# A change to a kernel

A Trainium2 kernel in raw Bass. Each change is traced through the code before it is run; then its result is given, and at the end why.

## The inputs

The reference program's inputs, by name, type and shape:

~~~text
L0_attn_a_x: float32 [2, 1024, 512]
L0_attn_a_w_qkv: float32 [1536, 512]
L0_attn_a_w_out: float32 [512, 512]
L0_attn_b_in_proj_w: float32 [2320, 512]
L0_attn_b_conv_w: float32 [1280, 1, 4]
L0_attn_b_conv_b: float32 [1280]
L0_attn_b_A_log: float32 [16]
L0_attn_b_D: float32 [16]
L0_attn_b_dt_bias: float32 [16]
L0_attn_b_norm_w: float32 [1024]
L0_attn_b_out_proj_w: float32 [512, 1024]
L0_ffn_gate_w: float32 [8, 512]
L0_ffn_w1: float32 [8, 704, 512]
L0_ffn_w2: float32 [8, 512, 352]
~~~

## The kernel

This version passes the check below. Parts that the changes do not touch are left out, as marked.

~~~python
from contextlib import ExitStack, contextmanager
import concourse.bass as bass
from concourse import mybir
F32 = mybir.dt.float32
BF16 = mybir.dt.bfloat16
F32R = mybir.dt.float32r
I32 = mybir.dt.int32
U32 = mybir.dt.uint32
ALU = mybir.AluOpType
ACT = mybir.ActivationFunctionType
AX = mybir.AxisListType
P = 128
BATCH, SEQ, D = 2, 1024, 512
ROWS = BATCH * SEQ
TILES = ROWS // P
TURNS = TILES // 2
TURNS_PER_BATCH = TURNS // BATCH
KD = D // P
# ... lines 19 to 23 left out
EXPERTS, TOPK, INTER = 8, 2, 352
KI = -(-INTER // P)
LAST_I = INTER - (KI - 1) * P
SLOTS = (TOPK * ROWS + EXPERTS * (P - 1)) // P
# ... lines 28 to 33 stand in the diff
CB = XBC // P
KY = INNER // P
WIN_COLS = 2 * INNER + 2 * STATE + MHEADS
class Chain:
    def __init__(self, eng, sem, turn=0, per_turn=0):
        self.eng, self.sem, self.turn, self.per_turn, self.n = eng, sem, turn, per_turn, 0
    def __call__(self, ins):
        self.n += 1
        ins.then_inc(self.sem, 1)
        self.eng.wait_ge(self.sem, self.turn * self.per_turn + self.n)
    def end(self):
        assert self.n == self.per_turn, self.n
def after(eng, sem, n):
    if not isinstance(n, int) or n > 0:
        eng.wait_ge(sem, n)
def cut(arena, at, *shape):
    n = 1
    for s in shape:
        n *= s
    v = arena[:, at:at + n]
    if len(shape) == 2:
        v = v.rearrange("p (a b) -> p a b", b=shape[1])
    if len(shape) == 3:
        v = v.rearrange("p (a b c) -> p a b c", b=shape[1], c=shape[2])
    return v, at + n
# ... lines 59 to 64 left out
def stage_semaphores(nc, tag):
    taken = []
    def sem(name):
        taken.append(nc.alloc_semaphore(name=f"{tag}_{name}"))
        return taken[-1]
# ... lines 70 to 72 left out
class Core:
    def __init__(self, nc, ctx):
        self.nc, self.ctx = nc, ctx
        self.bank = [ctx.enter_context(nc.psum_tensor(f"bank{i}", [P, 512], F32)) for i in range(8)]
# ... lines 77 to 90 left out
        self.halves = sb("halves", [P, 2, INNER], F32R)
        self.before = sb("before", [P, P], BF16)
# ... lines 93 to 98 left out
        self.gate = sb("gate", [P, KD, EXPERTS])
        self.logits = sb("logits", [P, TILES, EXPERTS])
        self.keep = sb("keep", [P, TURNS_PER_BATCH])
        left = (nc.sbuf_bytes_remaining - 64) // 4 // 8 * 8
# ... lines 103 to 119 stand in the diff
        self.xn_out = xn_rows[0:ROWS].rearrange("(t p) d -> t p d", p=P)
        self.xn, rows_at = cut(core.arena, rows_at, D)
        self.xnT, _ = cut(core.arena, rows_at, KD, P)
        self.st, at = cut(core.arena, at, 6)
        self.mv, at = cut(core.arena, at, 2)
        self.var_eps, at = cut(core.arena, at, 1)
        self.rstd, at = cut(core.arena, at, 1)
        self.end = at
# ... lines 128 to 130 left out
    def statistics(self, dve, link, x):
# ... lines 132 to 134 left out
        self.nc.vector.tensor_scalar(self.var_eps, self.mv[:, 1:2], EPS, None, ALU.add).then_inc(self.var_ready, 1)
# ... lines 136 to 145 left out
    def store(self, sp, n):
        sp.wait_ge(self.xn_ready, n + 1)
        where = slice(n, n + 1) if isinstance(n, int) else bass.ds(n, 1)
        sp.dma_start(self.xn_out[where].rearrange("a p d -> p a d"), self.xn.unsqueeze(1)).then_inc(self.stored, 16)
# ... lines 150 to 159 left out
    def product(self, pe, n, bank):
        pe.wait_ge(self.xnT_ready, n + 1)
        for k in range(KD):
            last = self.nc.tensor.matmul(bank[:, 0:EXPERTS], self.xnT[:, k], self.core.gate[:, k],
                                         start=(k == 0), stop=(k == KD - 1))
        last.then_inc(self.made, 1)
# ... lines 166 to 171 left out
def rounded(core, name, at, *shape, dt=F32R):
    n = 1
    for s in shape:
        n *= s
    v = core.nc.alloc_sbuf_tensor_at(name, [P, n], dt, offset=core.arena_offset + 4 * at).ap()
    return cut(v, 0, *shape)[0]
PASSES = ((0, 0), (1, 0), (0, 1))
def make_constants(core, spare_rows, w_qkv):
    nc = core.nc
    with stage_semaphores(nc, "const") as sem, ExitStack() as ctx:
# ... lines 182 to 232 left out
        def _(sp):
# ... lines 234 to 236 left out
            sp.wait_ge(zeroed, 16 * len(spare_rows))
# ... lines 238 to 244 stand in the diff
    x, at = cut(arena, at, 2, D)
    xn, at = cut(arena, at, D)
    xnT, at = cut(arena, at, KD, P)
    q, at = cut(arena, at, 2, KD, P)
    k_keys, at = cut(arena, at, KD, 2 * P)
    v, at = cut(arena, at, 2, D)
    probs, at = cut(arena, at, 2, 2 * HG, 2 * P)
    probsT, at = cut(arena, at, 2, 4, P)
    oT, at = cut(arena, at, KD, P)
    xo, at = cut(arena, at, D)
# ... lines 255 to 260 left out
    xres, at = cut(arena, at, 2, D)
    even_mask, at = cut(arena, at, P)
    even_mask = even_mask.bitcast(BF16)
    st, at = cut(arena, at, 6)
    mv, at = cut(arena, at, 2)
    var_eps, at = cut(arena, at, 1)
    rstd, at = cut(arena, at, 1)
    nmax, at = cut(arena, at, HEADS)
# ... lines 269 to 280 stand in the diff
        x_turned, xnT_ready = sem("x_turned"), sem("xnT_ready")
# ... lines 282 to 289 left out
        scored = Scoring(core, sem, xn_rows, scored_at, scored_at + 2 * D)
# ... lines 291 to 293 left out
        def _(sp):
            for par in range(2):
                sp.dma_start(x[:, par], x_in[par]).then_inc(x_loaded[par], 16)
            for par in range(2):
# ... lines 298 to 306 stand in the diff
            def load(t, par):
                sp.wait_ge(xn_ready, t - 1)
                sp.dma_start(x[:, par:par + 1], x_in[one(t)].rearrange("a p d -> p a d")).then_inc(x_loaded[par], 16)
            def load_again(t, par):
                sp.dma_start(xres[:, par:par + 1], x_in[one(t)].rearrange("a p d -> p a d"))\
# ... lines 312 to 332 stand in the diff
            def norm_power(n):
                pool.wait_ge(var_ready, n + 1)
                nc.gpsimd.tensor_tensor(rstd, var_eps, core.mhalf[:], ALU.pow).then_inc(rstd_ready, 1)
            def split(whole, parts, done, count):
                nc.gpsimd.tensor_copy(parts[0], whole).then_inc(done, 1)
                pool.wait_ge(done, count + 1)
                nc.gpsimd.tensor_tensor(parts[1], whole, parts[0], ALU.subtract).then_inc(done, 1)
# ... lines 340 to 354 left out
            def step(t, before, front=True, load=True):
                if before:
                    split_values(t - 1)
                if front:
                    split_rows(t + 1)
                weights_out(t, 2)
                if load:
                    norm_power(t + 2)
                weights_out(t, 3)
                if front:
                    weights_out(t + 1, 0)
                if before:
                    scored.power(pool, t - 1)
                if front:
                    weights_out(t + 1, 1)
# ... lines 370 to 384 left out
        def _(dve):
# ... lines 386 to 426 left out
            def add_input(t, par, turn):
                dve.wait_ge(again_loaded[par], 16 * turn + 16)
                dve.wait_ge(out_made, t + 1)
# ... lines 430 to 446 stand in the diff
                        pick_mask(turn_next)
                    scores_out(t + 1, 0, 1 - par, turn_next)
                if not first:
                    add_input(t - 1, 1 - par, turn if par else turn - 1)
                if front:
                    sums_out(t + 1, 0)
                if not first:
                    dve.wait_ge(added, t)
                    scored.statistics(dve, link, xo)
                if front:
# ... lines 457 to 462 stand in the diff
            normalise(0, 0)
# ... lines 464 to 493 left out
        def _(act):
# ... lines 495 to 510 left out
            def new_values_out(n, par):
                act.wait_ge(v_made, n + 1)
                after(act, pv_made, 4 * n)
                nc.scalar.activation(v[:, par], proj[:], ACT.Copy).then_inc(v_ready, 1)
# ... lines 515 to 522 left out
            def probs_out(t, g):
                for half, b in enumerate(turn_banks):
                    act.wait_ge(probs_turned, 8 * t + 2 * g + half + 1)
                    act.wait_ge(pv_made, 4 * t + g)
                    nc.scalar.activation(probsT[:, half], by_chunk(b[:]), ACT.Copy).then_inc(probsT_act, 1)
            def o_out(t):
# ... lines 529 to 537 stand in the diff
                probs_out(t, 1)
# ... lines 539 to 544 stand in the diff
                probs_out(t, 3)
                if front:
                    exponentials(t + 1, 0)
                    exponentials(t + 1, 1)
                o_out(t)
                if front:
                    new_values_out(t + 1, 1 - par)
# ... lines 552 to 570 stand in the diff
        def _(pe):
# ... lines 572 to 642 left out
            def step(t, par, first=False, front=True):
                begun = not (isinstance(t, int) and t < 2)
                turn_probs(t, 0)
                if begun:
                    pe.wait_ge(v_ready, t + 1)
                    scored.turn(pe, t - 2, proj)
                scores(t, 1, par)
                values(t, 0)
                if front:
                    turn_rows(t + 1)
                turn_probs(t, 1)
                if front:
                    queries(t + 1)
                if begun:
                    pe.wait_ge(max_ready, 4 * t + 4)
                    scored.product(pe, t - 2, small)
                values(t, 1)
                if front:
                    keys(t + 1)
                turn_probs(t, 2)
                if front:
                    scores(t + 1, 0, 1 - par)
                values(t, 2)
                turn_probs(t, 3)
                if not first:
                    if front:
                        pe.wait_ge(k_ready, t + 2)
                    else:
                        pe.wait_ge(scored.xnT_ready, t - 1)
                    output(t - 1)
                values(t, 3)
                if front:
                    new_values(t + 1)
# ... lines 676 to 683 left out
            pe.wait_ge(gate_in, 16)
# ... lines 685 to 695 left out
            scored.product(pe, TILES - 2, small)
# ... lines 697 to 720 stand in the diff
    best, at = cut(arena, at, T, 8)
    which, at = cut(arena, at, T, 8)
    which_f, at = cut(arena, at, T, K)
    chosen, at = cut(arena, at, K, T * E)
    both, at = cut(arena, at, (T + 1) * E)
    both = both.bitcast(BF16)[:, 0:(T + 1) * E].rearrange("p (t e) -> p t e", e=E)
    gap, at = cut(arena, at, T)
    gap_exp, at = cut(arena, at, T)
    den, at = cut(arena, at, T)
    w, at = cut(arena, at, K, T)
    need, at = cut(arena, at, E)
    need_i, at = cut(arena, at, E)
    slots_i, at = cut(arena, at, E)
    slots, at = cut(arena, at, E)
    end, at = cut(arena, at, E)
    start, at = cut(arena, at, E)
    place, at = cut(arena, at, T * E)
    picked, at = cut(arena, at, K, T * E)
    entry, at = cut(arena, at, K * T)
    entry_i, at = cut(arena, at, K * T)
    slot_i, at = cut(arena, at, K * T)
    spot_i, at = cut(arena, at, K * T)
    slot, at = cut(arena, at, K * T)
    spot, at = cut(arena, at, K * T)
    at_spot, at = cut(arena, at, K * T, P)
    by_slot, at = cut(arena, at, 3, K * T, SLOTS)
    empty, at = cut(arena, at, SLOTS)
# ... lines 748 to 753 stand in the diff
    tables_ready, lists_made = sem("tables"), sem("lists")
# ... lines 755 to 762 stand in the diff
            for t in range(T):
# ... lines 764 to 768 left out
            nc.vector.tensor_tensor(gap, best[:, :, 1], best[:, :, 0], ALU.subtract).then_inc(gap_ready, 1)
# ... lines 770 to 800 left out
            for k in range(K):
                part = slice(k * T, (k + 1) * T)
# ... lines 803 to 806 left out
                nc.vector.tensor_tensor(by_slot[:, 0, part], by_slot[:, 2, part], spread(core.rowid[:], 2, SLOTS),
                                        ALU.mult)
                nc.vector.tensor_tensor(by_slot[:, 1, part], by_slot[:, 2, part], spread(w[:, k], 2, SLOTS),
                                        ALU.mult).then_inc(tables_ready, 1)
            link(nc.vector.tensor_tensor(past, spread(core.count[:, 0:SLOTS], 2, E), spread(end, 1, SLOTS), ALU.is_ge))
# ... lines 812 to 817 stand in the diff
                                                op0=ALU.mult, op1=ALU.add))
            link(nc.vector.tensor_copy(index, index_f))
            link(nc.vector.tensor_copy(weight, bank[1][:, SLOTS:2 * SLOTS]))
        @block.scalar
        def _(act):
# ... lines 823 to 825 left out
        def _(pe):
# ... lines 827 to 833 left out
            for j in range(K * T):
                if j % T == 0:
                    pe.wait_ge(tables_ready, j // T + 1)
# ... lines 837 to 859 stand in the diff
    gate_made, mixer_in = sem("gate_made"), sem("mixer_in")
# ... lines 861 to 870 stand in the diff
                after(pool, rows_turned, s - 1)
                nc.gpsimd.nop(nofuse=True)
                nc.gpsimd.tensor_copy(from_rows[:, par:par + 1], index[:, bass.ds(s, 1)]).then_inc(picked, 1)
# ... lines 874 to 879 left out
            def add(s, par):
                nc.gpsimd.tensor_copy(to_rows[:, par:par + 1], index[:, bass.ds(s, 1)]).then_inc(placed, 1)
# ... lines 882 to 900 left out
            pool.wait_ge(added, 16 * SLOTS)
        @block.scalar
        def _(act):
# ... lines 904 to 910 stand in the diff
                nc.scalar.activation(silu[:, par], bank[1 + 2 * par][:, 0:INTER], ACT.Silu).then_inc(silu_ready, 1)
            def result(s, par):
# ... lines 913 to 919 stand in the diff
            turned(0, 0)
            turned(1, 1)
            gated(0, 0)
            for par in range(2):
                step(par, par)
            with act.Fori(1, loops) as i:
# ... lines 926 to 933 stand in the diff
            def product(s, par):
                dve.wait_ge(silu_ready, s + 1)
                dve.wait_ge(up_made, s + 1)
                nc.vector.nop(nofuse=True)
# ... lines 938 to 953 stand in the diff
            with dve.Fori(1, loops) as i:
# ... lines 955 to 1027 stand in the diff
    blocks = [slice(b * BLK, (b + 1) * BLK) for b in range(2)]
    raw = core.w_in_raw
    w_parts = (rounded(core, "w_in_high", 0, KD, WIN_COLS), rounded(core, "w_in_rest", KD * WIN_COLS, KD, WIN_COLS))
    at = 2 * KD * WIN_COLS
    w_out, at = cut(arena, at, KY, D)
    taps, at = cut(arena, at, CB, TAPS)
    tap_bias, at = cut(arena, at, CB)
    norm, at = cut(arena, at, KY)
    a_row, at = cut(arena, at, H)
    d_row, at = cut(arena, at, H)
    dtb_row, at = cut(arena, at, H)
    x, at = cut(arena, at, 2, D)
    xres, at = cut(arena, at, D)
    xn, at = cut(arena, at, 2, D)
    x_parts = [core.halves[:, part].rearrange("p (k r) -> p k r", k=KD) for part in range(2)]
    cin, at = cut(arena, at, CB, halo + PAIR)
    conv = []
    for slot in range(3):
        c, at = cut(arena, at, 2, PAIR)
# ... lines 1047 to 1049 left out
        c, at = cut(arena, at, CB, PAIR)
        xc.append(c)
    state, at = cut(arena, at, INNER)
    mid, at = cut(arena, at, INNER)
    scored_rows_at = at
    yT, at = cut(arena, at, KY, P)
    held, at = cut(arena, at, 2 * P + BLK + 4 * H)
    cb, at = cut(arena, at, BLK)
    pick, at = cut(arena, at, H // 2, BLK)
    a_pair, at = cut(arena, at, 2, H)
    da_wide, at = cut(arena, at, 4, P)
    st, at = cut(arena, at, 2, 6)
    mv, at = cut(arena, at, 2, 2)
    var_eps, at = cut(arena, at, 2)
    rstd, at = cut(arena, at, 2)
    u, at = cut(arena, at, 2 * H)
    mag, at = cut(arena, at, 2 * H)
    e_mag, at = cut(arena, at, 2 * H)
    ratio, at = cut(arena, at, 2 * H)
    ratio2, at = cut(arena, at, 2 * H)
    series, at = cut(arena, at, 2 * H)
    dt, at = cut(arena, at, 2, 2 * H)
    exps, at = cut(arena, at, 4 * H)
    kept, at = cut(arena, at, H)
    squares, at = cut(arena, at, 1)
    mean_eps, at = cut(arena, at, 1)
    rinv, at = cut(arena, at, 1)
    warm, at = cut(arena, at, 1)
# ... lines 1078 to 1094 left out
    unit_banks = (bank[0], bank[1], bank[0], bank[1], bank[0])
    columns = [slice(INNER + XBC - PAIR, WIN_COLS)]
# ... lines 1097 to 1103 stand in the diff
        chains = [sem("chain_first"), sem("chain_loop"), sem("chain_last")]
        cleared, a_exp, a_ready = sem("cleared"), sem("a_exp"), sem("a_ready")
# ... lines 1106 to 1108 left out
        halo_ready, z_made, z_ready = sem("halo_ready"), sem("z_made"), sem("z_ready")
# ... lines 1110 to 1122 left out
        scored = Scoring(core, sem, xn_rows, scored_rows_at, scored_at)
# ... lines 1124 to 1139 left out
        def _(sp):
            def one(t):
                return slice(t, t + 1) if isinstance(t, int) else bass.ds(t, 1)
            def store(t):
                sp.wait_ge(added, t + 1)
                sp.dma_start(x_out[one(t)].rearrange("a p d -> p a d"), xo.unsqueeze(1)).then_inc(stored, 16)
            def load(t, par):
                sp.dma_start(x[:, par:par + 1], x_in[one(t)].rearrange("a p d -> p a d")).then_inc(x_loaded[par], 16)
            def load_again(t):
                sp.dma_start(xres.unsqueeze(1), x_in[one(t)].rearrange("a p d -> p a d")).then_inc(again_loaded, 16)
# ... lines 1150 to 1173 left out
            turn(0, first=True)
# ... lines 1175 to 1187 stand in the diff
            nc.gpsimd.memset(state, 0.0).then_inc(cleared, 1)
            nc.gpsimd.memset(pick, 0.0).then_inc(cleared, 1)
            pool.wait_ge(cleared, 3)
            for b, rows in enumerate(blocks):
                nc.gpsimd.affine_select(out=pick[rows], in_=pick[rows], compare_op=ALU.not_equal, fill=1.0,
                                        base=-b * (H // 2), pattern=[[-1, H // 2], [0, BLK]], channel_multiplier=1)\
                    .then_inc(cleared, 1)
                pool.wait_ge(cleared, 4 + b)
# ... lines 1196 to 1202 left out
            def step(t, par, before, front):
                pool.wait_ge(exps_ready, t + 1)
                pool.wait_ge(xdt_ready, t + 1)
                after(pool, st_made, 4 * t)
                after(pool, squares_ready, t)
                nc.gpsimd.tensor_tensor(by_head(xlast), by_head(xdt), spread(exps[:, H:2 * H], 2, MHD), ALU.mult)\
                    .then_inc(xlast_ready, 1)
                if front and par == 0:
                    norm_power(t + 2, 0)
                    norm_power(t + 3, 1)
                if before:
                    mean_power(t - 1)
                pool.wait_ge(kept_ready, t + 1)
                after(pool, state_ready, 2 * t)
                after(pool, yo_made, 2 * t)
                nc.gpsimd.tensor_tensor(by_head(mid), by_head(state), spread(kept, 2, MHD), ALU.mult)\
                    .then_inc(mid_decayed, 1)
                after(pool, y_ready, t)
                pool.wait_ge(xs_ready, 2 * t + 2)
                nc.gpsimd.tensor_tensor(by_head(xskip), by_head(xs), spread(d_row, 2, MHD), ALU.mult)\
                    .then_inc(xskip_ready, 1)
                pool.wait_ge(mid_ready, 2 * t + 2)
                pool.wait_ge(mid_decayed, t + 1)
                nc.gpsimd.tensor_tensor(by_head(state), by_head(mid), spread(exps[:, 3 * H:4 * H], 2, MHD), ALU.mult)\
                    .then_inc(state_decayed, 1)
                if before:
                    scored.power(pool, t - 1)
# ... lines 1230 to 1640 left out
        def _(pe):
# ... lines 1642 to 1826 left out
            pe.wait_ge(cleared, 5)
# ... lines 1828 to 1834 left out
def hybrid_block(nc, x, w_qkv, w_out, in_w, conv_w, conv_b, a_log, d_skip, dt_bias, norm_w, out_w, gate, w1, w2, w2_tail, out):
    def tiles(rows):
        return rows[0:ROWS].rearrange("(t p) d -> t p d", p=P)
    with ExitStack() as ctx:
# ... lines 1839 to 1850 stand in the diff
def kernel(**inputs):
# ... lines 1852 to 1856 left out
    w1, w2 = a["L0_ffn_w1"], a["L0_ffn_w2"]
    n_e, two_i, d = w1.shape
    inner = w2.shape[2]
    whole = inner // 128 * 128
    w1 = w1.transpose(2, 0, 1).reshape(d // 128, 128, n_e, two_i).transpose(1, 2, 0, 3).reshape(128, n_e, -1)
    w2 = w2.transpose(2, 0, 1)
# ... lines 1863 to 1882 left out
    for name, v in laid.items():
        v = _np.ascontiguousarray(v)
        arrays[f"in_{name}_dram"] = v
        args.append(nc.dram_tensor(f"in_{name}_dram", v.shape, _mybir.dt.from_np(v.dtype), kind="ExternalInput").ap())
    rows = laid["x"].shape[0]
    args.append(nc.dram_tensor("out_dram", (rows + 128, d), _mybir.dt.float32, kind="ExternalOutput").ap())
# ... lines 1889 to 1891 left out
~~~

## The check

Each version is built for the chip and then run in the instruction-level simulator with its race detector on. The run must end, and the outputs must be finite and agree with the reference within bounds. A version can fail by a data race, a semaphore race, a deadlock, NaN or inf, wrong values, a read of memory that it has not written, or a refusal by the build. The simulator fills memory that was never written with NaN and refuses most reads of bytes that still belong to an earlier tile.

## Change 1, to the kernel above

~~~diff
--- before.py
+++ after.py
@@ -28,6 +28,8 @@
 SPARE = P
 W1E = KD * 2 * INTER
 W2E = KI * D
+WE = W1E + W2E
+RING = 4
 INNER, STATE, MHEADS, MHD, TAPS = 1024, 128, 16, 64, 4
 BLK = 64
 XBC = INNER + 2 * STATE
@@ -103,17 +105,13 @@
         self.arena_offset = -(-nc.sbuf_base // 32) * 32
         self.arena = sb("arena", [P, left])
         self.left = left
-        self.w1_at, self.w2_at = 0, EXPERTS * W1E
-        self.work_at = self.w2_at + EXPERTS * W2E
-        self.mamba_experts = 6
-        self.att_experts = 6
-        self.att_at = self.att_experts * W1E
+        self.work_at = RING * 2 * WE
+        self.ring = rounded(self, "ring", 0, RING, 2, WE)
+        self.att_at = 3 * WE
         self.w_in_at = left - KD * WIN_COLS
         self.w_in_raw = rounded(self, "w_in_raw", self.w_in_at, KD, WIN_COLS, dt=F32)
         self.wqkv, self.att_work_at = cut(self.arena, self.att_at, KD, 3 * D)
         self.wo, self.att_work_at = cut(self.arena, self.att_work_at, KD, D)
-        self.w1 = self.arena[:, 0:EXPERTS * W1E]
-        self.w2 = self.arena[:, self.w2_at:self.work_at]
 class Scoring:
     def __init__(self, core, sem, xn_rows, rows_at, at):
         self.core, self.nc = core, core.nc
@@ -238,7 +236,7 @@
         @block.scalar
         def _(act):
             act.dma_start(core.wqkv, w_qkv).then_inc(core.w_qkv_in, 16)
-def attention(core, x_in, x_out, xn_rows, w_out, gate, w1_dram, w2_dram, w2_tail):
+def attention(core, x_in, x_out, xn_rows, w_out, gate, w1_dram, w2_dram, w2_tail, w_split):
     nc, bank = core.nc, core.bank
     arena, at = core.arena, core.att_work_at
     wqkv, wo = core.wqkv, core.wo
@@ -269,12 +267,20 @@
     psum_p, at = cut(arena, at, HEADS)
     rinv, at = cut(arena, at, HEADS)
     scored_at = at
+    HALF, PIECE = WE // 2, WE // 4
+    assert TURNS == EXPERTS
+    whole, _ = cut(arena, 0, 2, HALF)
+    w_parts = [[rounded(core, f"expert_{name}{par}", first + par * HALF, 1, HALF) for par in range(2)]
+               for name, first in (("high", 2 * HALF), ("rest", 4 * HALF))]
     proj, pv, small = bank[0], bank[7], bank[2]
     score_banks, turn_banks = bank[2:6], (bank[6], bank[1])
     with stage_semaphores(nc, "att") as sem, ExitStack() as ctx:
         x_loaded = [sem("x_loaded0"), sem("x_loaded1")]
         again_loaded = [sem("again_loaded0"), sem("again_loaded1")]
-        experts_in, gate_in, w_out_in = sem("experts_in"), sem("gate_in"), sem("w_out_in")
+        gate_in, w_out_in = sem("gate_in"), sem("w_out_in")
+        half_in = [sem("half_in0"), sem("half_in1")]
+        half_high, half_rest = sem("half_high"), sem("half_rest")
+        half_out = [sem("half_out0"), sem("half_out1")]
         chains = [sem("chain_first"), sem("chain_loop"), sem("chain_last")]
         cleared, mask_copied = sem("cleared"), sem("mask_copied")
         var_ready, rstd_ready, xn_ready = sem("var_ready"), sem("rstd_ready"), sem("xn_ready")
@@ -298,9 +304,27 @@
                 sp.dma_start(xres[:, par], x_in[par]).then_inc(again_loaded[par], 16)
             sp.dma_start(core.gate[:], gate).then_inc(gate_in, 16)
             sp.dma_start(wo, w_out).then_inc(w_out_in, 16)
-            load_w1(core, sp, w1_dram, range(core.att_experts), experts_in)
             def one(t):
                 return slice(t, t + 1) if isinstance(t, int) else bass.ds(t, 1)
+            def load_half(e, par):
+                after(sp, half_out[par], 32 * e)
+                w1_rows = w1_dram[:, one(e)].rearrange("p a n -> p (a n)")
+                if par == 0:
+                    sp.dma_start(whole[:, 0], w1_rows[:, 0:HALF]).then_inc(half_in[0], 16)
+                    return
+                n = W1E - HALF
+                sp.dma_start(whole[:, 1, 0:n], w1_rows[:, HALF:W1E]).then_inc(half_in[1], 16)
+                sp.dma_start(whole[:, 1, n:n + (KI - 1) * D].rearrange("p (a k d) -> p a k d", a=1, k=KI - 1),
+                             w2_dram[:, one(e)]).then_inc(half_in[1], 16)
+                sp.dma_start(whole[0:LAST_I, 1, n + (KI - 1) * D:HALF].unsqueeze(1), w2_tail[:, one(e)])\
+                    .then_inc(half_in[1], 16)
+            def store_half(e, par):
+                sp.wait_ge(half_rest, 4 * e + 2 * par + 2)
+                for j in range(2):
+                    sp.dma_start(w_split[one(e), :, j, par * HALF:par * HALF + HALF].rearrange("a p n -> p a n"),
+                                 w_parts[j][par].bitcast(F32)).then_inc(half_out[par], 16)
+            load_half(0, 0)
+            load_half(0, 1)
             def store(t, par):
                 sp.wait_ge(added, t + 1)
                 sp.dma_start(x_out[one(t)].rearrange("a p d -> p a d"), xo.unsqueeze(1)).then_inc(stored, 16)
@@ -312,21 +336,29 @@
                     .then_inc(again_loaded[par], 16)
             load(2, 0)
             load(3, 1)
-            with sp.Fori(0, TURNS - 2) as i:
+            def step(i, par, ahead=True, again=True):
+                t = 2 * i + par
+                if ahead:
+                    load(t + 4, par)
+                store_half(i, par)
+                store(t, par)
+                if again:
+                    load_again(t + 2, par)
+                    load_half(i + 1, par)
+                scored.store(sp, t)
+            for par in range(2):
+                step(0, par)
+            with sp.Fori(1, TURNS - 2) as i:
                 for par in range(2):
-                    t = 2 * i + par
-                    load(t + 4, par)
-                    store(t, par)
-                    load_again(t + 2, par)
-                    scored.store(sp, t)
-            for t in range(TILES - 4, TILES):
-                store(t, t % 2)
-                if t < TILES - 2:
-                    load_again(t + 2, t % 2)
-                scored.store(sp, t)
+                    step(i, par)
+            for par in range(2):
+                step(TURNS - 2, par, ahead=False)
+            for par in range(2):
+                step(TURNS - 1, par, ahead=False, again=False)
             sp.wait_ge(stored, 16 * TILES)
             sp.wait_ge(scored.stored, 16 * TILES)
-            sp.wait_ge(experts_in, 16 * core.att_experts)
+            for par in range(2):
+                sp.wait_ge(half_out[par], 32 * EXPERTS)
         @block.gpsimd
         def _(pool):
             nc.gpsimd.memset(v, 0.0).then_inc(cleared, 1)
@@ -430,17 +462,24 @@
                 after(dve, stored, 16 * t)
                 after(dve, scored.xn_ready, t)
                 nc.vector.tensor_tensor(xo, proj[:], xres[:, par], ALU.add).then_inc(added, 1)
+            def expert_rest(e, par, piece):
+                dve.wait_ge(half_high, 4 * e + 2 * par + piece + 1)
+                part = slice(piece * PIECE, piece * PIECE + PIECE)
+                nc.vector.tensor_tensor(w_parts[1][par][:, 0, part], whole[:, par, part], w_parts[0][par][:, 0, part],
+                                        ALU.subtract).then_inc(half_rest, 1)
             def step(link, t, par, turn, first=False, front=True, load=True):
                 probs_out(t)
                 scores_out(t, 1, par, turn)
                 sums_out(t, 2)
                 if load:
                     statistics(link, t + 2, par, turn + 1)
+                expert_rest(turn, par, 0)
                 if not (isinstance(t, int) and t < 2):
                     scored.logits_out(dve, t - 2, small)
                 sums_out(t, 3)
                 if load:
                     normalise(t + 2, par)
+                expert_rest(turn, par, 1)
                 if front:
                     turn_next = turn + 1 if par else turn
                     if par:
@@ -457,6 +496,7 @@
                     sums_out(t + 1, 1)
                 if not first:
                     scored.normalise(dve, t - 1, xo)
+            nc.vector.memset(whole[LAST_I:P, 1, HALF - D:HALF], 0.0).then_inc(cleared, 1)
             nc.vector.memset(k_keys, 0.0).then_inc(cleared, 1)
             link = Chain(dve, chains[0])
             statistics(link, 0, 0, 0)
@@ -529,9 +569,16 @@
                 act.wait_ge(pv_made, 4 * t + 4)
                 after(act, o_split, 2 * t)
                 nc.scalar.activation(oT, by_chunk(pv[:]), ACT.Copy).then_inc(oT_ready, 1)
-            def step(t, par, front=True):
+            def expert_high(e, par, piece):
+                if piece == 0:
+                    act.wait_ge(half_in[par], (48 if par else 16) * (e + 1))
+                    after(act, half_out[par], 32 * e)
+                part = slice(piece * PIECE, piece * PIECE + PIECE)
+                nc.scalar.activation(w_parts[0][par][:, 0, part], whole[:, par, part], ACT.Copy).then_inc(half_high, 1)
+            def step(t, par, turn, front=True):
                 if not (isinstance(t, int) and t < 2):
                     scored.turned_out(act, t - 2, proj)
+                expert_high(turn, par, 0)
                 if front:
                     rows_out(t + 1)
                 exponentials(t, 2)
@@ -539,6 +586,7 @@
                 if front:
                     queries_out(t + 1, 1 - par)
                 exponentials(t, 3)
+                expert_high(turn, par, 1)
                 if front:
                     keys_out(t + 1, 1 - par)
                 probs_out(t, 2)
@@ -552,19 +600,19 @@
             rows_out(0)
             act.wait_ge(core.w_qkv_in, 16)
             nc.scalar.activation(wv_parts[0], wqkv[:, :, 2 * D:3 * D], ACT.Copy).then_inc(wv_split, 1)
-            act.wait_ge(cleared, 2)
+            act.wait_ge(cleared, 3)
             queries_out(0, 0)
             keys_out(0, 0)
             new_values_out(0, 0)
             exponentials(0, 0)
             exponentials(0, 1)
             for par in range(2):
-                step(par, par)
+                step(par, par, 0)
             with act.Fori(1, TURNS - 1) as i:
                 for par in range(2):
-                    step(2 * i + par, par)
-            step(TILES - 2, 0)
-            step(TILES - 1, 1, front=False)
+                    step(2 * i + par, par, i)
+            step(TILES - 2, 0, TURNS - 1)
+            step(TILES - 1, 1, TURNS - 1, front=False)
             scored.turned_out(act, TILES - 2, bank[3])
             scored.turned_out(act, TILES - 1, bank[3])
         @block.tensor
@@ -697,24 +745,21 @@
             scored.turn(pe, TILES - 1, bank[3])
             pe.wait_ge(scored.ready, TILES - 1)
             scored.product(pe, TILES - 1, small)
-def load_w1(core, eng, w1_dram, w1_of, done):
-    for e in w1_of:
-        eng.dma_start(core.w1[:, e * W1E:(e + 1) * W1E], w1_dram[:, e]).then_inc(done, 16)
-def load_w2(core, eng, w2_dram, w2_tail, done):
-    w2 = core.w2.rearrange("p (e k d) -> p e k d", e=EXPERTS, k=KI)
-    eng.dma_start(w2[:, :, 0:KI - 1], w2_dram).then_inc(done, 16)
-    eng.dma_start(w2[0:LAST_I, :, KI - 1], w2_tail).then_inc(done, 16)
-def experts(core, tag, x_rows, xn_rows, w1_dram, w2_dram, w2_tail, w1_of, in_w):
+def load_expert(core, eng, w_split, e, done):
+    eng.dma_start(core.ring[:, e % RING].bitcast(F32), w_split[e]).then_inc(done, 16)
+def experts(core, tag, x_rows, xn_rows, w_split, in_w):
     arena, at = core.arena, core.work_at
     index, at = cut(arena, at, SLOTS)
     weight, at = cut(arena, at, SLOTS)
-    owner, at = cut(arena, at, SLOTS)
-    index, owner = index.bitcast(U32), owner.bitcast(I32)
+    place, at = cut(arena, at, SLOTS)
+    needed, at = cut(arena, at, SLOTS)
+    ends, at = cut(arena, at, EXPERTS)
+    index, place, needed, ends = index.bitcast(U32), place.bitcast(I32), needed.bitcast(I32), ends.bitcast(I32)
     with stage_semaphores(core.nc, tag) as sem:
         weights_in = sem("weights_in")
-        sort_rows(core, sem, index, weight, owner, at, w1_dram, w2_dram, w2_tail, w1_of, weights_in)
-        run_slots(core, tag, sem, x_rows, xn_rows, index, weight, owner, weights_in, 16 * (len(w1_of) + 2), in_w, at)
-def sort_rows(core, sem, index, weight, owner, at, w1_dram, w2_dram, w2_tail, w1_of, weights_in):
+        sort_rows(core, sem, index, weight, place, needed, ends, at, w_split, weights_in)
+        run_slots(core, tag, sem, x_rows, xn_rows, index, weight, place, needed, ends, w_split, weights_in, in_w, at)
+def sort_rows(core, sem, index, weight, place_in_ring, needed, ends, at, w_split, weights_in):
     nc, bank, arena = core.nc, core.bank, core.arena
     E, T, K = EXPERTS, TILES, TOPK
     logits = core.logits
@@ -748,6 +793,8 @@
     index_f, at = cut(arena, at, SLOTS)
     past, at = cut(arena, at, SLOTS, E)
     owner_f, at = cut(arena, at, SLOTS)
+    owner, at = cut(arena, at, SLOTS)
+    owner = owner.bitcast(I32)
     assert at <= core.left
     chain = sem("sort_chain")
     both_ready, ranks_made, gap_ready, exp_ready = sem("both"), sem("ranks"), sem("gap"), sem("exp")
@@ -755,8 +802,7 @@
     with nc.Block() as block:
         @block.sync
         def _(sp):
-            load_w1(core, sp, w1_dram, w1_of, weights_in)
-            load_w2(core, sp, w2_dram, w2_tail, weights_in)
+            load_expert(core, sp, w_split, 0, weights_in)
         @block.vector
         def _(dve):
             link = Chain(dve, chain)
@@ -812,6 +858,11 @@
             link(nc.vector.tensor_reduce(owner_f, past, AX.X, ALU.add))
             link(nc.vector.tensor_scalar(owner_f, owner_f, float(E - 1), None, ALU.min))
             link(nc.vector.tensor_copy(owner, owner_f))
+            link(nc.vector.tensor_scalar(place_in_ring, owner, RING - 1, None, ALU.bitwise_and))
+            link(nc.vector.tensor_scalar(owner_f, owner_f, 16.0, 16.0, ALU.mult, ALU.add))
+            link(nc.vector.tensor_copy(needed, owner_f))
+            link(nc.vector.tensor_scalar(end, end, 1.0, None, ALU.max))
+            link(nc.vector.tensor_copy(ends, end))
             dve.wait_ge(lists_made, 1)
             link(nc.vector.tensor_scalar(empty, bank[1][:, 2 * SLOTS:3 * SLOTS], -1.0, 1.0, ALU.mult, ALU.add))
             link(nc.vector.scalar_tensor_tensor(out=index_f, in0=empty, scalar=core.spareid[:], in1=bank[1][:, 0:SLOTS],
@@ -837,23 +888,25 @@
                 last = nc.tensor.matmul(bank[1][:, 0:3 * SLOTS].rearrange("p (c s) -> p c s", c=3), at_spot[:, j],
                                         by_slot[:, :, j], start=(j == 0), stop=(j == K * T - 1))
             last.then_inc(lists_made, 1)
-def run_slots(core, tag, sem, x_rows, xn_rows, index, weight, owner, weights_in, weights_count, in_w, at):
+def run_slots(core, tag, sem, x_rows, xn_rows, index, weight, place, needed, ends, w_split, weights_in, in_w, at):
     nc, bank, arena = core.nc, core.bank, core.arena
     rows, at = cut(arena, at, 2, D)
-    rowsT, at = cut(arena, at, 2, KD * P)
+    rows_parts = [core.halves[:, j].rearrange("p (a n) -> p a n", a=2) for j in range(2)]
     silu, at = cut(arena, at, 2, INTER)
-    actT, at = cut(arena, at, 2, KI, P)
+    act_parts, at = [], -(-at // 8) * 8
+    for name in ("act_high", "act_rest"):
+        act_parts.append(rounded(core, f"{tag}_{name}", at, 2, KI * P))
+        at += 2 * KI * P
     y, at = cut(arena, at, 2, D)
     from_rows, at = cut(arena, at, 2)
     to_rows, at = cut(arena, at, 2)
     from_rows, to_rows = from_rows.bitcast(U32), to_rows.bitcast(U32)
     assert at <= core.w_in_at
-    w1 = core.w1.rearrange("p (e n) -> p e n", e=EXPERTS)
-    w2 = core.w2.rearrange("p (e n) -> p e n", e=EXPERTS)
     picked, placed = sem("index_read"), sem("index_to")
     *gathered, added = core.pool_dma[tag]
-    rows_turned, rowsT_ready, up_made, silu_ready = sem("rows_turned"), sem("rowsT_ready"), sem("up"), sem("silu")
-    act_ready, act_turned, actT_ready = sem("act_ready"), sem("act_turned"), sem("actT_ready")
+    rows_turned, rows_high, rows_rest = sem("rows_turned"), sem("rows_high"), sem("rows_rest")
+    up_made, silu_ready, cleared = sem("up"), sem("silu"), sem("cleared")
+    act_ready, act_turned, act_high, act_rest = sem("act_ready"), sem("act_turned"), sem("act_high"), sem("act_rest")
     y_made, y_ready = sem("y_made"), sem("y_ready")
     last, loops = SLOTS - 1, (SLOTS - 3) // 2
     assert SLOTS % 2
@@ -861,10 +914,17 @@
     with nc.Block() as block:
         @block.sync
         def _(sp):
+            for e in range(1, EXPERTS):
+                sp.wait_ge(weights_in, 16 * e)
+                if e == RING and in_w is not None:
+                    sp.wait_ge(rows_turned, 2)
+                    sp.dma_start(core.w_in_raw, in_w).then_inc(mixer_in, 16)
+                if e >= RING:
+                    sp.wait_ge(y_made, sp.value_load(ends[0:1, e - RING:e - RING + 1], min_val=1, max_val=SLOTS))
+                load_expert(core, sp, w_split, e, weights_in)
             if in_w is not None:
-                sp.wait_ge(rows_turned, 2)
-                sp.dma_start(core.w_in_raw, in_w).then_inc(mixer_in, 16)
                 sp.wait_ge(mixer_in, 16)
+            sp.wait_ge(weights_in, 16 * EXPERTS)
         @block.gpsimd
         def _(pool):
             def gather(s, par):
@@ -904,7 +964,7 @@
             def turned(s, par):
                 act.wait_ge(rows_turned, s + 1)
                 after(act, up_made, s - 1)
-                nc.scalar.activation(rowsT[:, par], bank[0][:], ACT.Copy).then_inc(rowsT_ready, 1)
+                nc.scalar.activation(rows_parts[0][:, par], bank[0][:], ACT.Copy).then_inc(rows_high, 1)
             def gated(s, par):
                 act.wait_ge(gate_made, s + 1)
                 after(act, act_turned, s - 1)
@@ -913,7 +973,12 @@
                 act.wait_ge(y_made, s + 1)
                 after(act, added, 16 * (s - 1))
                 nc.scalar.activation(y[:, par], bank[6 + par][:], ACT.Copy).then_inc(y_ready, 1)
+            def act_out(s, par):
+                act.wait_ge(act_turned, s + 1)
+                after(act, y_made, s - 1)
+                nc.scalar.activation(act_parts[0][:, par], bank[5][:, 0:KI * P], ACT.Copy).then_inc(act_high, 1)
             def step(s, par):
+                act_out(s, par)
                 gated(s + 1, 1 - par)
                 turned(s + 2, par)
                 result(s, par)
@@ -926,8 +991,10 @@
                 for par in range(2):
                     step(2 * i + par, par)
             step(last - 2, 0)
+            act_out(last - 1, 1)
             gated(last, 0)
             result(last - 1, 1)
+            act_out(last, 0)
             result(last, 0)
         @block.vector
         def _(dve):
@@ -938,16 +1005,21 @@
                 nc.vector.scalar_tensor_tensor(out=silu[:, par], in0=silu[:, par], scalar=weight[:, bass.ds(s, 1)],
                                                in1=bank[2 + 2 * par][:, 0:INTER], op0=ALU.mult, op1=ALU.mult)\
                     .then_inc(act_ready, 1)
-            def act_out(s, par):
-                dve.wait_ge(act_turned, s + 1)
-                after(dve, y_made, s - 1)
-                nc.vector.tensor_copy(actT[:, par, 0:KI - 1],
-                                      bank[5][:, 0:(KI - 1) * P].rearrange("p (a b) -> p a b", b=P))
-                nc.vector.tensor_copy(actT[0:LAST_I, par, KI - 1], bank[5][0:LAST_I, (KI - 1) * P:KI * P])\
-                    .then_inc(actT_ready, 1)
+            def rest_of_act(s, par):
+                dve.wait_ge(act_high, s + 1)
+                nc.vector.tensor_tensor(act_parts[1][:, par], bank[5][:, 0:KI * P], act_parts[0][:, par], ALU.subtract)\
+                    .then_inc(act_rest, 1)
+            def rest_of_rows(s, par):
+                dve.wait_ge(rows_high, s + 1)
+                nc.vector.tensor_tensor(rows_parts[1][:, par], bank[0][:], rows_parts[0][:, par], ALU.subtract)\
+                    .then_inc(rows_rest, 1)
             def step(s, par):
-                act_out(s, par)
+                rest_of_act(s, par)
                 product(s + 1, 1 - par)
+                rest_of_rows(s + 2, par)
+            nc.vector.memset(bank[5][:], 0.0).then_inc(cleared, 1)
+            for par in range(2):
+                rest_of_rows(par, par)
             product(0, 0)
             for par in range(2):
                 step(par, par)
@@ -955,73 +1027,83 @@
                 for par in range(2):
                     step(2 * i + par, par)
             step(last - 2, 0)
-            step(last - 1, 1)
-            act_out(last, 0)
+            rest_of_act(last - 1, 1)
+            product(last, 0)
+            rest_of_act(last, 0)
         @block.tensor
         def _(pe):
             def turn(s, par, turn):
                 pe.wait_ge(gathered[par], 16 * turn + 16)
-                after(pe, rowsT_ready, s)
+                after(pe, rows_rest, s)
                 for k in range(KD):
                     last = nc.tensor.transpose(bank[0][:, k * P:k * P + P], rows[:, par, k * P:k * P + P],
                                                core.ident[:])
                 last.then_inc(rows_turned, 1)
-            def up(s, par, part, e):
+            def weights(at, b, first, n):
+                return core.ring[0:P, bass.ds(at, 1), b, first:first + n].rearrange("p a n -> p (a n)")
+            def up(s, par, part, at):
                 if part == 0:
-                    pe.wait_ge(rowsT_ready, s + 1)
+                    pe.wait_ge(rows_rest, s + 1)
                     after(pe, act_ready, s - 1)
-                for k in range(KD):
-                    at = (2 * k + part) * INTER
-                    last = nc.tensor.matmul(bank[1 + 2 * par + part][:, 0:INTER], rowsT[:, par, k * P:k * P + P],
-                                            w1[:, bass.ds(e, 1), at:at + INTER].rearrange("p a n -> p (a n)"),
-                                            start=(k == 0), stop=(k == KD - 1))
+                for a, b in PASSES:
+                    for k in range(KD):
+                        last = nc.tensor.matmul(bank[1 + 2 * par + part][:, 0:INTER],
+                                                rows_parts[a][:, par, k * P:k * P + P],
+                                                weights(at, b, (2 * k + part) * INTER, INTER),
+                                                start=((a, b, k) == (0, 0, 0)), stop=((a, b) == PASSES[-1] and k == KD - 1))
                 last.then_inc(up_made if part else gate_made, 1)
             def turn_act(s, par):
                 pe.wait_ge(act_ready, s + 1)
-                after(pe, actT_ready, s)
+                after(pe, act_rest, s)
                 for k in range(KI):
                     n = P if k < KI - 1 else LAST_I
                     last = nc.tensor.transpose(bank[5][0:n, k * P:k * P + P], silu[:, par, k * P:k * P + n],
                                                core.ident[:])
                 last.then_inc(act_turned, 1)
-            def expert_of(s):
-                return pe.value_load(owner[0:1, bass.ds(s, 1)], min_val=0, max_val=EXPERTS - 1)
-            def down(s, par, e):
-                pe.wait_ge(actT_ready, s + 1)
+            def place_of(s):
+                return pe.value_load(place[0:1, bass.ds(s, 1)], min_val=0, max_val=RING - 1)
+            def expert_here(s):
+                pe.wait_ge(weights_in, pe.value_load(needed[0:1, bass.ds(s, 1)], min_val=16, max_val=16 * EXPERTS))
+            def down(s, par, at):
+                pe.wait_ge(act_rest, s + 1)
                 after(pe, y_ready, s - 1)
-                for k in range(KI):
-                    n = P if k < KI - 1 else LAST_I
-                    last = nc.tensor.matmul(bank[6 + par][:], actT[0:n, par, k],
-                                            w2[0:n, bass.ds(e, 1), k * D:k * D + D].rearrange("p a n -> p (a n)"),
-                                            start=(k == 0), stop=(k == KI - 1))
+                for a, b in PASSES:
+                    for k in range(KI):
+                        n = P if k < KI - 1 else LAST_I
+                        last = nc.tensor.matmul(bank[6 + par][:], act_parts[a][0:n, par, k * P:k * P + P],
+                                                weights(at, b, W1E + k * D, D)[0:n],
+                                                start=((a, b, k) == (0, 0, 0)), stop=((a, b) == PASSES[-1] and k == KI - 1))
                 last.then_inc(y_made, 1)
             def step(s, par, turn_after):
-                mine, following = expert_of(s), expert_of(s + 1)
+                mine, following = place_of(s), place_of(s + 1)
+                expert_here(s + 1)
                 up(s + 1, 1 - par, 0, following)
                 turn_act(s, par)
                 up(s + 1, 1 - par, 1, following)
                 turn(s + 2, par, turn_after)
                 down(s, par, mine)
             turn(0, 0, 0)
-            pe.wait_ge(weights_in, weights_count)
-            first = expert_of(0)
+            first = place_of(0)
+            expert_here(0)
             up(0, 0, 0, first)
             up(0, 0, 1, first)
             turn(1, 1, 0)
+            pe.wait_ge(cleared, 1)
             for par in range(2):
                 step(par, par, 1)
             with pe.Fori(1, loops) as i:
                 for par in range(2):
                     step(2 * i + par, par, i + 1)
             step(last - 2, 0, last // 2)
-            before_last, last_one = expert_of(last - 1), expert_of(last)
+            before_last, last_one = place_of(last - 1), place_of(last)
+            expert_here(last)
             up(last, 0, 0, last_one)
             turn_act(last - 1, 1)
             up(last, 0, 1, last_one)
             down(last - 1, 1, before_last)
             turn_act(last, 0)
             down(last, 0, last_one)
-def mamba(core, x_in, x_out, xn_rows, out_w, conv_w, conv_b, a_log, d_skip, dt_bias, norm_w, w1_dram):
+def mamba(core, x_in, x_out, xn_rows, out_w, conv_w, conv_b, a_log, d_skip, dt_bias, norm_w):
     nc, bank, arena = core.nc, core.bank, core.arena
     H, PAIR, halo = MHEADS, 2 * P, TAPS - 1
     REPS = P // 32
@@ -1097,7 +1179,7 @@
     columns += [slice(INNER + j * PAIR, INNER + j * PAIR + PAIR) for j in range(UNITS - 1)]
     columns += [slice(j * PAIR, j * PAIR + PAIR) for j in range(INNER // PAIR)]
     with stage_semaphores(nc, "mam") as sem, ExitStack() as ctx:
-        w_out_here, rows_here, experts_in = sem("w_out"), sem("rows_here"), sem("experts_in")
+        w_out_here, rows_here = sem("w_out"), sem("rows_here")
         w_high, w_rest, w_out_normed = sem("w_high"), sem("w_rest"), sem("w_out_normed")
         x_loaded = [sem("x_loaded0"), sem("x_loaded1")]
         again_loaded = sem("again_loaded")
@@ -1175,13 +1257,10 @@
             with sp.Fori(1, TURNS - 2) as i:
                 turn(i)
             turn(TURNS - 2, front=False)
-            sp.wait_ge(z_ready, 2 * TILES)
-            load_w1(core, sp, w1_dram, range(core.mamba_experts), experts_in)
             turn(LAST, front=False)
             finish(TILES - 1)
             sp.wait_ge(stored, 16 * TILES)
             sp.wait_ge(scored.stored, 16 * TILES)
-            sp.wait_ge(experts_in, 16 * core.mamba_experts)
         @block.gpsimd
         def _(pool):
             nc.gpsimd.memset(cin[:, :, 0:halo], 0.0).then_inc(cleared, 1)
@@ -1839,12 +1918,12 @@
         core = Core(nc, ctx)
         mid = nc.dram_tensor("mid_rows", (ROWS + SPARE, D), F32).ap()
         xn_rows = nc.dram_tensor("normalised_rows", (ROWS + SPARE, D), F32).ap()
-        weights = (w1, w2, w2_tail)
+        w_split = nc.dram_tensor("expert_halves", (EXPERTS, P, 2, WE), F32).ap()
         make_constants(core, [rows[ROWS:ROWS + SPARE] for rows in (mid, xn_rows, out)], w_qkv)
-        attention(core, tiles(x), tiles(mid), xn_rows, w_out, gate, *weights)
-        experts(core, "moe_a", mid, xn_rows, *weights, range(core.att_experts, EXPERTS), in_w)
-        mamba(core, tiles(mid), tiles(out), xn_rows, out_w, conv_w, conv_b, a_log, d_skip, dt_bias, norm_w, w1)
-        experts(core, "moe_b", out, xn_rows, *weights, range(core.mamba_experts, EXPERTS), None)
+        attention(core, tiles(x), tiles(mid), xn_rows, w_out, gate, w1, w2, w2_tail, w_split)
+        experts(core, "moe_a", mid, xn_rows, w_split, in_w)
+        mamba(core, tiles(mid), tiles(out), xn_rows, out_w, conv_w, conv_b, a_log, d_skip, dt_bias, norm_w)
+        experts(core, "moe_b", out, xn_rows, w_split, None)
 def _by_partition(w):
     import numpy as _np
     return _np.ascontiguousarray(w.T.reshape(-1, 128, w.shape[0]).transpose(1, 0, 2))
~~~

### Trace

1. Hunks, in order.
- `WE`, `RING`; `Core` gets `ring`, new `work_at` and `att_at`; `w1`, `w2` go.
- `attention`: buffers `whole`, `w_parts`; semaphores `half_in`, `half_high`, `half_rest`, `half_out`.
- SP: `load_half`, `store_half`, peeled loop; `experts_in` goes.
- DVE: `expert_rest`, a memset on `cleared`. ACT: `expert_high`, `cleared` 2 to 3.
- `load_expert`; `place`, `needed`, `ends`; five new links in `sort_rows`.
- `run_slots`: `rows_parts`, `act_parts`, SP ring loads, split copies on ACT and DVE, memset of bank 5, three-pass matmuls.
- `mamba` loses its w1 load; `w_split` in DRAM.

2. Numbers. KD=4, KI=3, LAST_I=96, SLOTS=5112//128=39, W1E=2816, W2E=1536, WE=4352, HALF=2176, PIECE=1088, TURNS=8=EXPERTS. `work_at`=34816 words, as before. `whole` covers 0..4352, high 4352..8704, rest 8704..13056=`att_at`, so `wqkv` starts just past them. Attention moves down from 16896. `run_slots` used 117+4548 words and now uses 168+4292, so its assert loosens. The old assert gives `left`≥34816+4665+9280; the printed sort cuts total under 10000 words, so 86 more fit.

3. Layout of half 1. n=640; 640+1024=1664; the tail fills 1664..2176 on partitions 0..95. Are partitions 96..127 there read unwritten? `memset(whole[LAST_I:P, 1, HALF - D:HALF])` writes them once, no DMA touches them, and ACT passes `wait_ge(cleared, 3)` first. Stored order is w1 then w2, matching `weights(at, b, W1E + k * D, D)`.

4. `cleared`. Printed increments: Pool's `v`, DVE's `whole`, DVE's `k_keys`: three, matching the wait. Any other wait on `cleared` in attention lies in left-out lines.

5. Split chain, e=0, par=1. Three DMAs raise `half_in[1]` to 48; ACT waits 48, the full sum. `half_high` reaches 3, 4; DVE waits 4·0+2+piece+1=3, 4. `half_rest` reaches 4; `store_half` waits 4. Two stores give `half_out[1]`=32. `load_half(1,1)` waits 32, which follows DVE's reads of `whole`, which follow ACT's through `half_high`. ACT rewrites the high part after `half_out`≥32e; DVE's write of the rest part follows through `half_high`. For e=7, par=1: 384, 31/32, 32, final 256=`32 * EXPERTS`. The next load cannot increment `half_in` before the earlier wait was met.

6. Cycle in attention? SP step t waits `xn_ready` t+3 and `half_rest` (both DVE step t), then `added` t+1 (DVE step t+1), then issues the half needed by ACT step t+2. DVE step t+1 needs `half_high` of ACT step t+1, whose half was issued in SP step t−1. The printed PE waits leading to `output(t)` in PE step t+1 name nothing from ACT step t+2. Loads: x up to tile 15 at i=5; expert 7 at i=6, where `again` is true. No cycle forms. The removed `experts_in` waits guarded only the removed DMAs.

7. Sort. `past` compares slot numbers with `end`, so `end` counts slots. `owner` is written before `bitwise_and`, `owner_f` is rescaled only after its copy, and `end` is raised only after `past`; each `link` waits for completion. `needed`=16·owner+16 lies in 16..128. The Trainium skill, "DVE: scalar operands, raw-bit mode, write accounting and state across instructions", states that AND is exact on the lane and that an immediate is a raw pattern, so 3 masks owner to 0..3. SP and PE read these lists in the next block; the block-end ordering is not printed.

8. Ring. Expert 0 lands in slot 0 (0..8704) after attention's final `half_out` waits. The Trainium skill, "DMA: Bandwidth & Descriptors", warns that two DMAs in flight on one semaphore blur the count; `sp.wait_ge(weights_in, 16 * e)` keeps one in flight. It also says a float32r destination casts and needs GpSimd; `.bitcast(F32)` makes both sides float32. Expert e≥4 overwrites slot e−4 after `y_made`≥`ends[e-4]`, raised by the last matmul of `down`; matmuls complete in program order, so that expert's `up` reads are over as well. The bytes are written and read under the name `ring`.

9. Can the ring stall? `expert_here(s + 1)` precedes `down(s)`, so `y_made` can reach only s. If s+1 is the first slot of expert e, `ends[e-1]`=s+1, and `ends[e-4]`≤s holds for s≥1 whenever one of experts e−3..e−1 owns a slot. With about five slots each: ends 5, 10, 15, 20; expert 4 needs `y_made`≥5, and PE asks for it at s=19. For s≥1 a stall requires three consecutive experts without any of 4096 picks. Spare slots map to expert 7, slot 3, needed 128. The `rows_turned`≥2 wait at e=4 needs only expert 0.

10. Bank 0. PE `turn(s)` waits `rows_rest`≥s; ACT reads after `rows_turned` s+1; DVE reads after `rows_high` s+1. The three engines are serial, as the bank rule in the Trainium skill, "PSUM — Partial Sum Buffer", demands. DVE takes one PSUM input, which is legal. `rows_parts` is [P,2,512] from `halves`; ACT overwrites after `up_made`≥s−1, and DVE inherits that.

11. Bank 5. ACT now reads 384 columns on 128 partitions; the last transpose writes only 0..95 of columns 256..384. The memset fills the rest, and `pe.wait_ge(cleared, 1)` precedes the first `turn_act`, which precedes ACT's read. `turn_act(s)` waits `act_rest`≥s. `act_parts` is rewritten after `y_made`≥s−1. `down` reads 96 partitions for k=2.

12. Counts. loops=18; steps run s=0,1, 2..35, 36. `turned` and `rest_of_rows` cover 0..38; `act_out` and `rest_of_act` cover 0..36, 37, 38; `product` 0..37, then 38. s=0: PE `up(1)` needs `rows_rest` 2 from DVE's prologue, fed by `turned(1,1)` and `turn(1,1,0)`. `turn_act(0)` needs `product(0)`, fed by `gated(0,0)`. s=20: `up(21)` needs `rest_of_rows(21)` of DVE step 19, after `product(20)`, fed by PE step 19. Tail: `up(38)` needs 39, given by step 36. Every wait points to earlier work.

13. Accumulation. `start` holds only at (0,0,0) and each group owns its bank. The passes sum high·high, rest·high and high·rest; only rest·rest is dropped. Whether float32r operands at a register offset, filled by DMA, or 36 register-addressed matmuls a step meet a build limit, the Trainium skill does not say.

14. Weighing. No certain fault appears in the printed lines. Possible ones, ranked: a build refusal around step 13, an unseen wait on `cleared`, the data-dependent stall of step 9. The riskiest new access is the ring overwrite, closed by `sp.wait_ge(y_made, sp.value_load(ends[...]))` together with `expert_here`. The version is expected to pass.

Verdict before the run: it passes the check (chance of passing: 63 in 100).

### Result

The version passed the check. It also gave the right result on a Trainium2 chip.

## Why change 1 passed

A near version read memory that it had not written, or went out of bounds:

~~~text
RuntimeError: Attempt to read data for sbuf tensor arena (id: 26) accessed memory that's potentially conflicting with
  - expert_rest1_181 (line 174, 
~~~

From that version to this one:

~~~diff
--- before.py
+++ after.py
@@ -108,5 +108,5 @@
         self.work_at = RING * 2 * WE
         self.ring = rounded(self, "ring", 0, RING, 2, WE)
-        self.att_at = 2 * WE
+        self.att_at = 3 * WE
         self.w_in_at = left - KD * WIN_COLS
         self.w_in_raw = rounded(self, "w_in_raw", self.w_in_at, KD, WIN_COLS, dt=F32)
@@ -272,5 +272,5 @@
     whole, _ = cut(arena, 0, 2, HALF)
     w_parts = [[rounded(core, f"expert_{name}{par}", first + par * HALF, 1, HALF) for par in range(2)]
-               for name, first in (("high", 2 * HALF), ("rest", 0))]
+               for name, first in (("high", 2 * HALF), ("rest", 4 * HALF))]
     proj, pv, small = bank[0], bank[7], bank[2]
     score_banks, turn_banks = bank[2:6], (bank[6], bank[1])
~~~

The tightest place is the arena layout of the split buffers. `whole` covers words 0..4352, the high parts start at `2 * HALF` (4352..8704), and the rest parts start at `4 * HALF` (8704..13056). `self.att_at = 3 * WE` = 13056 puts `wqkv` just past them, so `whole`, the split parts and `wqkv` share no bytes.

In the near version `("rest", 0)` placed `expert_rest1` on words 2176..4352, the bytes of `whole[:, 1]`, which is a view of `arena`. There `expert_rest` writes its two pieces under the name `expert_rest1` over words 2176..4352, while `whole[:, 1]` is read under the name `arena`. The rule comes from the message and the check's description: most reads through `arena` are refused on bytes that still belong to another tensor. The message names the two tensors but not the instruction. The refused read is likely that of piece 1 of half 1 for expert 1, in `expert_high`: each load rewrites the other bytes of `whole` through `arena`, but partitions 96..127 of words 3840..4352 are cleared only once, and `expert_rest` for expert 0 has since written them as `expert_rest1`. Half 0 is reloaded in full, which fits a message that names `expert_rest1`. `att_at = 2 * WE` only fitted that shorter layout and does not overlap the high parts.

The simulator shows a name conflict. Whether the in-place subtraction would harm a chip run is not run. The passing version also gave the right result on the chip.

The trace in hindsight. The forecast was right. Step 2 decided it: it placed the rest parts at 8704..13056, apart from `whole`, ending at `att_at`. It checked the overlap with `wqkv` but did not state the naming rule that the near version broke.

Step 2 says "86 more fit". The growth of the sort is 86 words: `index`, `weight`, `place`, `needed`, `ends` take 164 against 117, which is 47 more, and `owner` adds 39, so 86 is right. Step 13 miscounts: its "36 register-addressed matmuls a step" are 33, 24 in the two `up` calls and 9 in `down`; nothing rested on it.

Steps 4, 6 and 7 rested on left-out lines, and step 9 on an assumed spread of picks. The result settles the build doubt of step 13, the `cleared` count, and the ring stall for these inputs only.

To carry over. When a change adds aliases made by `rounded` over the arena, write out each word range and check that no `arena` view is read while its bytes still belong to another named tensor, and that the next region's start moves past them if it is in use at the same time.
